# A change to a kernel

A Trainium2 kernel in Tile for eight cores. Each change is traced through the code before it is run; then its result is given, and at the end why.

## The inputs

From the reference program:

~~~python
kernel_name = 'mk_xattn_seq_d1_seqx_r4_6f484b'
~~~

The reference program's inputs, by name, type and shape, before any split over the cores:

~~~text
x: bfloat16 [16, 256, 256]
ctx_1024: bfloat16 [16, 256, 256]
L0_xattn_sa_wq: bfloat16 [256, 256]
L0_xattn_sa_bq: bfloat16 [256]
L0_xattn_sa_wk: bfloat16 [256, 256]
L0_xattn_sa_bk: bfloat16 [256]
L0_xattn_sa_wv: bfloat16 [256, 256]
L0_xattn_sa_bv: bfloat16 [256]
L0_xattn_sa_wo: bfloat16 [256, 256]
L0_xattn_sa_bo: bfloat16 [256]
L0_xattn_ca_wq: bfloat16 [256, 256]
L0_xattn_ca_bq: bfloat16 [256]
L0_xattn_ca_wk: bfloat16 [256, 256]
L0_xattn_ca_bk: bfloat16 [256]
L0_xattn_ca_wv: bfloat16 [256, 256]
L0_xattn_ca_bv: bfloat16 [256]
L0_xattn_ca_wo: bfloat16 [256, 256]
L0_xattn_ca_bo: bfloat16 [256]
L0_xattn_ln1_g: bfloat16 [256]
L0_xattn_ln1_b: bfloat16 [256]
L0_xattn_ln2_g: bfloat16 [256]
L0_xattn_ln2_b: bfloat16 [256]
L0_xattn_ln3_g: bfloat16 [256]
L0_xattn_ln3_b: bfloat16 [256]
L0_xattn_router_w: bfloat16 [256, 8]
L0_xattn_router_b: bfloat16 [8]
L0_xattn_e_w1: bfloat16 [8, 256, 1024]
L0_xattn_e_b1: bfloat16 [8, 1024]
L0_xattn_e_w2: bfloat16 [8, 1024, 256]
L0_xattn_e_b2: bfloat16 [8, 256]
~~~

## The kernel

This version passes the check below. Parts that the changes do not touch are left out, as marked.

~~~python
from concourse import bass, mybir
import concourse.tile as tile
from concourse.libnrt import PhysicalAddress, get_dma_mask_from_physical, logical_to_physical_core_id
from concourse.masks import make_identity
F32 = mybir.dt.float32
BF = mybir.dt.bfloat16
F16 = mybir.dt.float16
I32 = mybir.dt.int32
U32 = mybir.dt.uint32
ACT = mybir.ActivationFunctionType
ALU = mybir.AluOpType
AX = mybir.AxisListType
ET = mybir.EngineType
H, HD, D, FF, E = 16, 16, 256, 1024, 8
SHIFT = 20.0
REC_LO, REC_HI = 1e-30, 1e28
def input_shard_spec():
    c = ("core_a", "core_b", "hbm")
    return {"x": (c, None, None), "ctx_1024": (c, None, None)}
def kernel(tc, ins, outs):
    nc = tc.nc
    P = 128
    NT = 4
    T = NT * P
    NS = 2 * T
    out = outs[0]
    I = lambda n: ins["L0_xattn_" + n]
    import contextlib
    with contextlib.ExitStack() as st:
        cp = st.enter_context(tc.sbuf_pool(name="const", bufs=1))
        wk = st.enter_context(tc.sbuf_pool(name="work", bufs=2))
        aps = contextlib.ExitStack()
        pa = aps.enter_context(tc.psum_pool(name="psa", bufs=2))
        ident = cp.tile([P, P], BF, name="ident")
        make_identity(nc, ident[:])
        ones = cp.tile([P, P], BF, name="ones")
        nc.vector.memset(ones[:], 1.0)
        msk = cp.tile([P, 8], F32, name="msk")
# ... lines 39 to 43 left out
        mhalf = cp.tile([P, 2], F32, name="mhalf")
        nc.vector.memset(mhalf[:], -0.5)
        shiftc = cp.tile([P, 1], F32, name="shiftc")
        nc.vector.memset(shiftc[:], -SHIFT)
        e0 = cp.tile([P, P], BF, name="e0")
        nc.vector.memset(e0[:], 0.0)
        nc.vector.memset(e0[0:1, :], 1.0)
        def load_w(name, eng):
            t = cp.tile([P, 2, D], BF, name="w_" + name)
            eng.dma_start(out=t[:], in_=I(name).rearrange("(a p) f -> p a f", p=P))
            return t
        tload = cp.tile([1, 1], F32, name="tload")
        nc.scalar.activation(tload[:], shiftc[0:1, :], ACT.Exp)
        x_sb = cp.tile([P, NT, D], BF, name="in_x")
        c_sb = cp.tile([P, NT, D], BF, name="in_c")
        xv = ins["x"].rearrange("b (i p) d -> p b i d", p=P)
        cv = ins["ctx_1024"].rearrange("b (i p) d -> p b i d", p=P)
        W = {}
        bc = {}
        def load_bc(n, eng, width=D):
            t = cp.tile([P, width], BF, name="bc_" + n)
            eng.dma_start(out=t[:], in_=I(n)[:].partition_broadcast(P))
            bc[n] = t
        cols0 = cp.tile([6, P], BF, name="cols0")
        COLS_A = ("ca_bq", "ln1_g", "ln1_b", "ln2_g", "ln2_b")
        colsA = cp.tile([10, P], BF, name="colsA")
        colsB = cp.tile([64, P], BF, name="colsB")
        def load_col(t, j, n, eng):
            eng.dma_start(out=t[2 * j:2 * j + 2, :], in_=I(n).rearrange("(a p) -> a p", p=P))
        nc.sync.dma_start(out=x_sb[:, 0:2], in_=xv[:, 0])
        load_col(cols0, 1, "sa_bk", nc.scalar)
        W["sa_wk"] = load_w("sa_wk", nc.sync)
        load_col(cols0, 0, "sa_bq", nc.scalar)
        W["sa_wq"] = load_w("sa_wq", nc.sync)
        nc.scalar.dma_start(out=x_sb[:, 2:4], in_=xv[:, 1])
        W["sa_wv"] = load_w("sa_wv", nc.sync)
        load_bc("sa_bv", nc.sync)
        nc.sync.dma_start(out=c_sb[:, 0:2], in_=cv[:, 0])
        nc.sync.dma_start(out=c_sb[:, 2:4], in_=cv[:, 1])
        W["ca_wk"] = load_w("ca_wk", nc.sync)
        load_col(cols0, 2, "ca_bk", nc.sync)
        W["sa_wo"] = load_w("sa_wo", nc.sync)
        load_bc("sa_bo", nc.sync)
        rw = cp.tile([P, 2, E], BF, name="rw")
        b2 = cp.tile([E, D], BF, name="b2")
        W["ca_wq"], W["ca_wo"], W["ca_wv"] = (cp.tile([P, 2, D], BF, name="w_" + n) for n in ("ca_wq", "ca_wo", "ca_wv"))
        for n, w in (("ca_bv", D), ("ca_bo", D), ("ln3_g", D), ("ln3_b", D), ("router_b", E)):
            bc[n] = cp.tile([P, w], BF, name="bc_" + n)
        def load_rest():
            for j, n in enumerate(COLS_A):
                load_col(colsA, j, n, nc.sync)
            nc.sync.dma_start(out=W["ca_wq"][:], in_=I("ca_wq").rearrange("(a p) f -> p a f", p=P))
        def load_rest2():
            for n in ("ca_wv", "ca_wo"):
                nc.sync.dma_start(out=W[n][:], in_=I(n).rearrange("(a p) f -> p a f", p=P))
                if n == "ca_wv":
                    nc.sync.dma_start(out=bc["ca_bv"][:], in_=I("ca_bv")[:].partition_broadcast(P))
            for n in ("ca_bo", "router_b", "ln3_g", "ln3_b"):
                nc.sync.dma_start(out=bc[n][:], in_=I(n)[:].partition_broadcast(P))
            nc.sync.dma_start(out=rw[:], in_=I("router_w").rearrange("(a p) e -> p a e", p=P))
            nc.sync.dma_start(out=b2[:], in_=I("e_b2")[:, :])
            nc.sync.dma_start(out=colsB[:], in_=I("e_b1").rearrange("e (a p) -> (e a) p", p=P))
        w1 = [cp.tile([P, 2, FF], BF, name=f"w1_{e}") for e in range(E)]
        w2 = [cp.tile([P, 8, D], BF, name=f"w2_{e}") for e in range(E)]
        st.enter_context(tc.manual_schedule(engines={ET.PE, ET.Activation, ET.DVE, ET.Pool}))
        ident16 = cp.tile([P, P], F16, name="ident16")
        tri = cp.tile([P, P], BF, name="tri")
        iota_s = cp.tile([P, T], F16, name="iota_s")
        iota_e = cp.tile([P, E], F32, name="iota_e")
        sid = cp.tile([P, NS // P], F32, name="sid")
        def late_consts():
            nc.gpsimd.tensor_copy(ident16[:], ident[:])
            nc.gpsimd.affine_select(out=tri[:], in_=ones[:], compare_op=ALU.is_gt, fill=0.0,
                                    base=0, pattern=[[1, P]], channel_multiplier=-1)
            nc.gpsimd.iota(iota_s[:], pattern=[[1, T]], base=1, channel_multiplier=0,
                           allow_small_or_imprecise_dtypes=True)
            nc.gpsimd.iota(iota_e[:], pattern=[[1, E]], base=0, channel_multiplier=0,
                           allow_small_or_imprecise_dtypes=True)
            nc.gpsimd.iota(sid[:], pattern=[[P, NS // P]], base=1, channel_multiplier=1,
                           allow_small_or_imprecise_dtypes=True)
            nc.gpsimd.memset(Vc[:, :, :, HD:HD + 1], 1.0)
        cneg = cp.tile([P, 4, P], BF, name="cneg")
        nc.vector.memset(cneg[:], 0.0)
        nc.gpsimd.affine_select(out=cneg[:], in_=cneg[:], compare_op=ALU.is_ge, fill=-1.0e30, base=0,
                                pattern=[[0, 4], [1, P]], channel_multiplier=-1)
        colS = cp.tile([P, 6], F32, name="colS")
        colA = cp.tile([P, 10], F32, name="colA")
        colB = cp.tile([P, 64], F32, name="colB")
        CB = {n: 2 * j for j, n in enumerate(("sa_bq", "sa_bk", "ca_bk") + COLS_A)}
        def col(n, g):
            k = CB[n] + g
            return colS[:, k:k + 1] if k < 6 else colA[:, k - 6:k - 5]
        def cols_T(src, n, dst):
            ps = pa.tile([P, n], BF, name="pcol", tag="M")
            nc.tensor.transpose(ps[:], src, ident[:n, :n])
            nc.vector.tensor_copy(dst, ps[:])
        def pair_T(src, dst, b, act=False):
            ps = pa.tile([P, 2, 2, P], BF, name="tp", tag="M")
            for i in range(2):
                for a in range(2):
                    nc.tensor.transpose(ps[:, a, i, :], src[:, 2 * b + i, a * P:(a + 1) * P], ident[:])
            o = dst[:, :, b * 256:(b + 1) * 256]
            i = ps[:].rearrange("p a i t -> p a (i t)")
            if act:
                nc.scalar.copy(o, i)
            else:
                nc.vector.tensor_copy(o, i)
        def proj_T(wt, srcT, g, tsl, dst, bias, act=False):
            n = tsl.stop - tsl.start
            ps = pa.tile([P, 512], F32, name="pj", tag="M")
            for a in range(2):
                nc.tensor.matmul(ps[:, :n], lhsT=wt[:, a, g * P:(g + 1) * P], rhs=srcT[:, a, tsl],
                                 start=(a == 0), stop=(a == 1))
            if act:
                nc.scalar.activation(dst, ps[:, :n], ACT.Identity, bias=bias)
            else:
                nc.vector.tensor_scalar(out=dst, in0=ps[:, :n], scalar1=bias, scalar2=None, op0=ALU.add)
        def proj_V(wt, srcT, V, bv, b):
            ps = pa.tile([P, 2, D], F32, name="pv", tag="M")
            for i in range(2):
                for a in range(2):
                    nc.tensor.matmul(ps[:, i, :], lhsT=srcT[:, a, (2 * b + i) * P:(2 * b + i + 1) * P],
                                     rhs=wt[:, a, :], start=(a == 0), stop=(a == 1))
            nc.vector.tensor_tensor(out=V[:, 2 * b:2 * b + 2, :, 0:HD],
                                    in0=ps[:].rearrange("p i (h e) -> p i h e", h=H),
                                    in1=bv[:].rearrange("p (h e) -> p h e", h=H).unsqueeze(1).to_broadcast(
                                        [P, 2, H, HD]), op=ALU.add)
        att = contextlib.ExitStack()
        ap_ = att.enter_context(tc.sbuf_pool(name="attn", bufs=1))
        xT = ap_.tile([P, 2, T], BF, name="xT")
        cT = ap_.tile([P, 2, T], BF, name="cT")
        Qs = ap_.tile([P, 2, T], BF, name="Qs")
        Qc = ap_.tile([P, 2, T], BF, name="Qc")
        Kb = [ap_.tile([P, 2, T], BF, name=f"Kb{k}") for k in range(2)]
        Ks32 = ap_.tile([P, H, T // 2], F32, name="Ks")
        Ks = Ks32[:].bitcast(BF)
        Kc32 = ap_.tile([P, H, T // 2], F32, name="Kc")
        Kc = Kc32[:].bitcast(BF)
        Vs = ap_.tile([P, NT, H, HD + 1], BF, name="Vs")
        Vc = ap_.tile([P, NT, H, HD + 1], BF, name="Vc")
        x1T = ap_.tile([P, 2, T], BF, name="x1T")
        recs = cp.tile([P, 2 * NT, H], F32, name="recs")
        x2 = cp.tile([P, NT, D], BF, name="x2")
        x2T = cp.tile([P, 2, T], BF, name="x2T")
# ... lines 188 to 191 left out
        yst32 = [cp.tile([P, 2, T // 2], F32, name=f"yst{k}") for k in range(3)]
        yst = [t[:].bitcast(BF) for t in yst32]
        def mask_heads(b, heads, eng):
            c = slice(b * 256, b * 256 + 256)
            for h in heads:
                o, i, m = Ks[:, h, c], Kb[0][:, h // 8, c], msk[:, h % 8:h % 8 + 1]
                if eng is nc.vector:
                    eng.tensor_scalar(out=o, in0=i, scalar1=m, scalar2=None, op0=ALU.mult)
                else:
                    eng.tensor_tensor(out=o, in0=i, in1=m.to_broadcast([P, 256]), op=ALU.mult)
        def spread(K, kb, js, c):
            v = K.rearrange("p (g j) t -> p j g t", j=8)
            for j in js:
                r = slice(HD * j, HD * j + HD)
                nc.sync.dma_start(out=v[r, j, :, c], in_=kb[r, :, c])
        def load_experts():
            for e in range(E):
                nc.sync.dma_start(out=w1[e][:], in_=I("e_w1")[e].rearrange("(a p) f -> p a f", p=P))
                nc.sync.dma_start(out=w2[e][:], in_=I("e_w2")[e].rearrange("(a p) d -> p a d", p=P))
        ORDER = (1, 0, 3, 2)
        class Post:
            def __init__(self, i, O, wo, bo, res, g, bb, dstT, tail):
                self.__dict__.update(i=i, O=O, wo=wo, bo=bo, res=res, g=g, bb=bb, dstT=dstT, tail=tail,
                                     ps=None, mv=None)
                rec = recs[:, ORDER.index(i) + (0 if wo is W["sa_wo"] else NT), :]
                nc.vector.reciprocal(rec, O[:, :, HD])
                self.on = wk.tile([P, D], BF, name="on")
                nc.vector.tensor_tensor(out=self.on[:].rearrange("p (h e) -> p h e", h=H), in0=O[:, :, 0:HD],
                                        in1=rec.unsqueeze(2).to_broadcast([P, H, HD]), op=ALU.mult)
            def tr(self):
                self.oT = wk.tile([P, 2, P], BF, name="oT")
                ps = pa.tile([P, 2, P], BF, name="tp", tag="S" if self.tail else "M")
                for a in range(2):
                    nc.tensor.transpose(ps[:, a, :], self.on[:, a * P:(a + 1) * P], ident[:])
                nc.vector.tensor_copy(self.oT[:], ps[:])
            def pre(self):
                if self.ps is None:
                    self.ps = pa.tile([P, D], F32, name="pw", tag="O" if self.tail else "M")[:]
                nc.tensor.matmul(self.ps, lhsT=e0[:], rhs=bc[self.bo][:], start=True, stop=False)
                self.res(self.ps, self.i)
            def wo_(self):
# ... lines 233 to 236 left out
                if self.mv is None:
                    self.mv = wk.tile([P, 2], F32, name="mv", tag="mvt" if self.tail else "mv")
                    self.rstd = wk.tile([P, 1], F32, name="rstd", tag="rst" if self.tail else "rstd")
                stats = wk.tile([P, 6], F32, name="stats")
                if not self.tail:
                    r = wk.tile([P, D], F32, name="r", bufs=3)
# ... lines 243 to 249 left out
            def z_(self):
                self.z = wk.tile([P, D], BF, name="z")
                nc.vector.tensor_scalar(out=self.z[:], in0=self.ps, scalar1=self.mv[:, 0:1],
                                        scalar2=self.rstd[:], op0=ALU.subtract, op1=ALU.mult)
            def trz(self):
                if self.tail:
                    pss = [pa.tile([P, P], BF, name="tz", tag="S")[:] for a in range(2)]
                else:
                    t = pa.tile([P, 2, P], BF, name="tz", tag="M")
                    pss = [t[:, a, :] for a in range(2)]
                for a in range(2):
                    nc.tensor.transpose(pss[a], self.z[:, a * P:(a + 1) * P], ident[:])
                for a in range(2):
                    o = self.dstT[:, a, self.i * P:(self.i + 1) * P]
                    if self.tail and a == 0:
                        nc.scalar.activation(o, pss[a], ACT.Identity, bias=col(self.bb, a), scale=col(self.g, a))
                    else:
                        nc.vector.tensor_scalar(out=o, in0=pss[a], scalar1=col(self.g, a), scalar2=col(self.bb, a),
                                                op0=ALU.mult, op1=ALU.add)
        def res_sa(ps, i):
            nc.tensor.matmul(ps, lhsT=ident[:], rhs=x_sb[:, i, :], start=False, stop=False)
        def res_ca(ps, i):
            for a in range(2):
                nc.tensor.matmul(ps[:, a * P:(a + 1) * P], lhsT=x1T[:, a, i * P:(i + 1) * P], rhs=ident[:],
                                 start=False, stop=False)
        def q_ca(i):
            ps = pa.tile([P, 2, P], F32, name="pq", tag="M")
            for g in range(2):
                for a in range(2):
                    nc.tensor.matmul(ps[:, g, :], lhsT=W["ca_wq"][:, a, g * P:(g + 1) * P],
                                     rhs=x1T[:, a, i * P:(i + 1) * P], start=(a == 0), stop=(a == 1))
            for g in range(2):
                nc.vector.tensor_scalar(out=Qc[:, g, i * P:(i + 1) * P], in0=ps[:, g, :],
                                        scalar1=col("ca_bq", g), scalar2=None, op0=ALU.add)
        def warm(n):
            ps = pa.tile([P, 512], F32, name="warm", tag="S")
            for _ in range(n):
                nc.tensor.matmul(ps[:], lhsT=ident[:], rhs=w1[0][:, 0, 0:512], start=True, stop=True)
        lg = cp.tile([P, NT, E], F32, name="lg")
        mx = cp.tile([P, NT, 8], F32, name="mx")
        ix = cp.tile([P, NT, 8], U32, name="ix")
        def logits(i):
            plg = pa.tile([P, E], F32, name="plg", tag="M")
            for a in range(2):
                nc.tensor.matmul(plg[:], lhsT=x2T[:, a, i * P:(i + 1) * P], rhs=rw[:, a, :],
                                 start=(a == 0), stop=(a == 1))
            nc.vector.tensor_tensor(out=lg[:, i], in0=plg[:], in1=bc["router_b"][:], op=ALU.add)
            nc.vector.max(mx[:, i, :], lg[:, i, :])
            nc.vector.max_index(ix[:, i, :], mx[:, i, :], lg[:, i, :])
        def x2_rows(i, act=False):
            ps = pa.tile([P, 2, P], BF, name="tx", tag="M")
            for a in range(2):
                nc.tensor.transpose(ps[:, a, :], x2T[:, a, i * P:(i + 1) * P], ident[:])
            src = ps[:].rearrange("p a d -> p (a d)")
            if act:
                nc.scalar.copy(x2[:, i, :], src)
            else:
                nc.vector.tensor_copy(x2[:, i, :], src)
        PE_MASK = (1,)
        units = []
        for Q, K, V, causal in ((Qs, Ks, Vs, True), (Qc, Kc, Vc, False)):
            for i in ORDER:
                kts = (0,) if causal and i % 2 == 0 else (0, 1)
                nh = 8 // len(kts)
                for u in range(H // nh):
                    units.append((Q, K, V, causal, i, kts, range(u * nh, u * nh + nh)))
        NU = len(units)
        pt, Ot = {}, {}
        def scores(n):
            Q, K, V, causal, i, kts, heads = units[n]
            S = pa.tile([P, 1024], F32, name="S", tag="S")
            w = len(heads) * P
            by_pe = causal and i in PE_MASK
            if by_pe:
                for c in range((len(kts) - 1) * w, len(kts) * w, 512):
                    nc.tensor.matmul(S[:, c:c + 512], lhsT=ident[:], rhs=cneg[:].rearrange("p a q -> p (a q)"),
                                     start=True, stop=False, skip_group_check=True)
            for kt in kts:
                for j, h in enumerate(heads):
                    k0 = (i // 2) * 256 + kt * P
                    c = kt * w + j * P
                    nc.tensor.matmul(S[:, c:c + P], lhsT=K[:, h, k0:k0 + P],
                                     rhs=Q[:, h // 8, i * P:(i + 1) * P],
                                     start=not (by_pe and kt == kts[-1]), stop=True, skip_group_check=True)
            p = ap_.tile([P, len(kts), len(heads), P], BF, name="p", tag="p", bufs=6)
            pt[n] = p
            nc.scalar.activation(p[:].rearrange("p k h q -> p (k h q)"), S[:], ACT.Exp, bias=shiftc[:], scale=0.25)
        def causal_mask(n):
            Q, K, V, causal, i, kts, heads = units[n]
            if causal and i not in PE_MASK:
                pm = pt[n][:, len(kts) - 1]
                nc.gpsimd.affine_select(out=pm, in_=pm, compare_op=ALU.is_ge, fill=0.0, base=0,
                                        pattern=[[0, len(heads)], [1, P]], channel_multiplier=-1)
        def av(n):
            Q, K, V, causal, i, kts, heads = units[n]
            if heads[0] == 0:
                Ot[causal, i] = pa.tile([P, H * (HD + 1)], F32, name="o", tag="O")
            O = Ot[causal, i][:].rearrange("p (h e) -> p h e", h=H)
            p = pt.pop(n)
            for j, h in enumerate(heads):
                for kt in kts:
                    nc.tensor.matmul(O[:, h, :], lhsT=p[:, kt, j, :], rhs=V[:, 2 * (i // 2) + kt, h, :],
                                     start=(kt == 0), stop=(kt == kts[-1]))
            return O if heads[-1] == H - 1 else None
        def make_post(causal, i, O, tail=False):
            if causal:
                return Post(i, O, W["sa_wo"], "sa_bo", res_sa, "ln1_g", "ln1_b", x1T, tail)
            return Post(i, O, W["ca_wo"], "ca_bo", res_ca, "ln2_g", "ln2_b", x2T, tail)
        full = slice(0, T)
        b0, b1 = slice(0, 256), slice(256, 512)
        def pre_warm(n):
            t = pa.tile([P, P], F32, name="pw0", tag="S")
            for _ in range(n):
                nc.tensor.matmul(t[:], lhsT=ones[:], rhs=ones[:], start=True, stop=True)
        pre_warm(24)
        pair_T(x_sb, xT, 0)
        cols_T(cols0[0:4], 4, colS[:, 0:4])
        pre_warm(4)
        proj_T(W["sa_wk"], xT, 0, b0, Kb[0][:, 0, b0], col("sa_bk", 0), act=True)
        mask_heads(0, range(0, 4), nc.vector)
        proj_T(W["sa_wq"], xT, 0, b0, Qs[:, 0, b0], col("sa_bq", 0), act=True)
        proj_T(W["sa_wk"], xT, 1, b0, Kb[0][:, 1, b0], col("sa_bk", 1), act=True)
        scores(0)
        mask_heads(0, range(4, 8), nc.vector)
        proj_T(W["sa_wq"], xT, 1, b0, Qs[:, 1, b0], col("sa_bq", 1))
        pair_T(x_sb, xT, 1)
        mask_heads(0, range(8, 12), nc.vector)
        scores(1)
        proj_T(W["sa_wk"], xT, 0, b1, Kb[0][:, 0, b1], col("sa_bk", 0), act=True)
        proj_T(W["sa_wk"], xT, 1, b1, Kb[0][:, 1, b1], col("sa_bk", 1), act=True)
        spread(Ks, Kb[0], range(4, 8), b1)
        load_rest()
        todo = {n: [] for n in range(NU + 8)}
        early = {n: [] for n in range(NU + 8)}
        first = {n: [] for n in range(NU + 8)}
        def at(n, f, *args, **kw):
            todo[n].append(lambda: f(*args, **kw))
        ck = lambda g, b: (W["ca_wk"], cT, g, b, Kb[1][:, g, b], col("ca_bk", g))
        at(0, late_consts)
        at(0, mask_heads, 0, range(12, 16), nc.vector)
        at(0, proj_V, W["sa_wv"], xT, Vs, bc["sa_bv"], 0)
        at(1, mask_heads, 1, range(8, 12), nc.gpsimd)
        at(1, proj_T, W["sa_wq"], xT, 0, b1, Qs[:, 0, b1], col("sa_bq", 0))
        at(1, mask_heads, 1, range(0, 4), nc.vector)
        at(2, proj_T, W["sa_wq"], xT, 1, b1, Qs[:, 1, b1], col("sa_bq", 1))
        at(2, cols_T, cols0[:], 6, colS[:])
        at(3, pair_T, c_sb, cT, 0)
        at(4, proj_T, *ck(0, b0))
        at(5, proj_T, *ck(1, b0))
        at(5, spread, Kc, Kb[1], range(8), b0)
        at(5, load_rest2)
        at(6, cols_T, colsA[:], 10, colA[:])
        at(6, proj_V, W["sa_wv"], xT, Vs, bc["sa_bv"], 1)
        at(11, pair_T, c_sb, cT, 1)
        at(12, proj_T, *ck(0, b1))
        at(13, proj_T, *ck(1, b1))
        at(13, spread, Kc, Kb[1], range(8), b1)
        at(13, load_experts)
        at(12, proj_V, W["ca_wv"], cT, Vc, bc["ca_bv"], 0)
        at(16, proj_V, W["ca_wv"], cT, Vc, bc["ca_bv"], 1)
        for k in range(3):
            at(13 + k, nc.gpsimd.memset, yst32[k][:], 0.0)
        at(20, cols_T, colsB[:], 64, colB[:])
        def schedule_post(n, causal, i, O):
            post = make_post(causal, i, O)
            pl = lambda k, f, *a: first[n + k].append(lambda: f(*a))
            pl(1, post.tr)
            if causal and i == ORDER[0]:
                pl(2, post.wo_)
                pl(4, post.z_)
                pl(5, post.trz)
                early[n + 6].append(lambda: q_ca(i))
            elif causal and i == ORDER[1]:
                pl(3, post.wo_)
                pl(5, post.z_)
                pl(6, post.trz)
                early[n + 7].append(lambda: q_ca(i))
            elif causal:
                pl(2, post.wo_)
                pl(4, post.z_)
                pl(5, post.trz)
                pl(6, q_ca, i)
            else:
                k = 1 if i == ORDER[2] else 0
                pl(2, post.wo_)
                pl(4 - k, post.z_)
                pl(5 - k, post.trz)
                pl(6 - k, logits, i)
                pl(6 - k, x2_rows, i)
        def run_units():
            nxt = 0
            for n in range(NU):
                for f in early[n]:
                    f()
                if n + 2 < NU:
                    scores(n + 2)
                causal_mask(n)
                while nxt <= n - (2 if units[nxt][3] and units[nxt][4] not in PE_MASK else 1):
                    O = av(nxt)
                    if O is not None:
                        schedule_post(n, units[nxt][3], units[nxt][4], O)
                    nxt += 1
                for f in first[n] + todo[n]:
                    f()
        ixf = cp.tile([P, 2, NT], F32, name="ixf")
        M12 = cp.tile([P, 2, NT, E], BF, name="M12")
        C12 = cp.tile([P, 2, NT, E], BF, name="C12")
        M = cp.tile([P, NT, E], BF, name="M")
        C = cp.tile([P, NT, E], BF, name="C")
        ex = cp.tile([P, NT, 8], F32, name="ex")
        toti = cp.tile([1, 2, E], I32, name="toti")
        sme = cp.tile([P, NT], F32, name="sme")
        dp = cp.tile([P, NT], F32, name="dp")
        p1 = cp.tile([P, NT, E], F32, name="p1")
        tot = cp.tile([P, E], F32, name="tot")
        ie_b = iota_e[:].unsqueeze(1).unsqueeze(1).to_broadcast([P, 2, NT, E])
        ix_b = ixf[:].unsqueeze(3).to_broadcast([P, 2, NT, E])
        def routing():
            nc.vector.tensor_copy(ixf[:], ix[:, :, 0:2].rearrange("p i k -> p k i"))
            nc.vector.tensor_tensor(out=M12[:], in0=ie_b, in1=ix_b, op=ALU.is_equal)
            nc.vector.tensor_tensor(out=M[:], in0=M12[:, 0], in1=M12[:, 1], op=ALU.add)
            nc.gpsimd.tensor_tensor(out=ex[:], in0=mx[:], in1=mx[:, :, 0:1].to_broadcast([P, NT, 8]),
                                    op=ALU.subtract)
            nc.scalar.activation(ex[:], ex[:], ACT.Exp)
            ptot = pa.tile([P, 2, E], F32, name="ptot", tag="M")
            for i in range(NT):
                nc.tensor.matmul(ptot[:, 0, :], lhsT=ones[:], rhs=M[:, i], start=(i == 0), stop=(i == NT - 1))
            ppos = pa.tile([P, NT, E], F32, name="ppos", tag="M")
            for i in range(NT):
                for j in range(i + 1):
                    nc.tensor.matmul(ppos[:, i, :], lhsT=(tri if j == i else ones)[:], rhs=M[:, j, :],
                                     start=(j == 0), stop=(j == i))
            nc.vector.tensor_tensor(out=C12[:], in0=ie_b, in1=ix_b, op=ALU.is_gt)
            nc.vector.tensor_scalar(out=toti[:, 0, :], in0=ptot[0:1, 0, :], scalar1=1.0, scalar2=float(T),
                                    op0=ALU.max, op1=ALU.min)
            nc.vector.tensor_tensor(out=C[:], in0=C12[:, 0], in1=C12[:, 1], op=ALU.add)
            nc.vector.tensor_reduce(out=sme[:], in_=ex[:], axis=AX.X, op=ALU.add)
            nc.vector.tensor_tensor(out=dp[:], in0=ex[:, :, 1], in1=ex[:, :, 0], op=ALU.subtract)
            nc.vector.scalar_tensor_tensor(out=p1[:], in0=ppos[:], scalar=1.0, in1=M[:],
                                           op0=ALU.add, op1=ALU.mult)
            nc.vector.reciprocal(sme[:], sme[:])
            nc.vector.tensor_tensor(out=dp[:], in0=dp[:], in1=sme[:], op=ALU.mult)
            nc.scalar.activation(dp[:], dp[:], ACT.Exp)
            poff = pa.tile([P, E], F32, name="poff", tag="M")
            for i in range(NT):
                nc.tensor.matmul(poff[:], lhsT=ones[:], rhs=C[:, i], start=(i == 0), stop=(i == NT - 1))
            return poff
        def routing_end(poff):
            nc.vector.tensor_copy(tot[:], poff[:])
            nc.vector.tensor_scalar(out=toti[:, 1, :], in0=poff[0:1, :], scalar1=0.0, scalar2=float(NS),
                                    op0=ALU.max, op1=ALU.min)
            nc.vector.tensor_scalar(out=toti[:, 1, E - 1:E], in0=poff[0:1, E - 1:E], scalar1=float(NS - T),
                                    scalar2=float(NS), op0=ALU.max, op1=ALU.min)
        okt = cp.tile([P, 2 * NT * H], BF, name="okt")
        ok1 = cp.tile([P, 2 * NT * H], BF, name="ok1")
        bad = cp.tile([1, 1], I32, name="bad")
        low = cp.tile([1, 1], F32, name="low")
        def guard(lo, hi):
            r = recs[:, lo:hi, :].rearrange("p i h -> p (i h)")
            o = okt[:, lo * H:hi * H]
            nc.gpsimd.tensor_scalar(out=ok1[:, lo * H:hi * H], in0=r, scalar1=REC_LO, scalar2=None, op0=ALU.is_ge)
            nc.gpsimd.tensor_scalar(out=o, in0=r, scalar1=REC_HI, scalar2=None, op0=ALU.is_le)
            nc.gpsimd.tensor_tensor(out=o, in0=o, in1=ok1[:, lo * H:hi * H], op=ALU.mult)
        def guard_mm():
            pg = pa.tile([1, 2 * NT * H], F32, name="pg", tag="S")
            nc.tensor.matmul(pg[:], lhsT=ones[:, 0:1], rhs=okt[:], start=True, stop=True)
            return pg
        def guard_flag(pg):
            nc.vector.tensor_reduce(out=low[:], in_=pg[:], axis=AX.X, op=ALU.min)
            nc.vector.tensor_scalar(out=bad[:], in0=low[:], scalar1=P - 0.5, scalar2=None, op0=ALU.is_lt)
        def exact():
            cmask = ex_.tile([P, 3 * P], F32, name="cmask")
# ... lines 522 to 524 left out
            for Q, K, V, wo, bo, g_, b_, dstT, causal in (
                    (Qs, Ks, Vs, W["sa_wo"], "sa_bo", "ln1_g", "ln1_b", x1T, True),
                    (Qc, Kc, Vc, W["ca_wo"], "ca_bo", "ln2_g", "ln2_b", x2T, False)):
                with tc.For_i(0, NT, 1) as k:
                    i = (k + ORDER[-1] + 1) % NT
                    q0 = i * P
                    b = i // 2
                    qt = ex_.tile([P, 2, P], BF, name="qt")
                    nc.vector.tensor_copy(qt[:], Q[:, :, bass.ds(q0, P)])
                    on = ex_.tile([P, D], BF, name="on_x")
                    with tc.For_i(0, 8, 1) as j:
                        kj = ex_.tile([P, 2, 2 * P], BF, name="kj")
                        kv = K.rearrange("p (g r) t -> p g (r t)", g=2)
                        nc.vector.tensor_copy(kj[:], kv[:, :, bass.ds(j * T + b * (2 * P), 2 * P)])
                        vj = ex_.tile([P, 2, 2, HD + 1], BF, name="vj")
# ... lines 540 to 544 left out
                        S = pa.tile([P, 2, 2 * P], F32, name="Sx", tag="S")
                        for g in range(2):
                            nc.tensor.matmul(S[:, g, :], lhsT=qt[:, g, :], rhs=kj[:, g, :], start=True, stop=True)
                        sc = ex_.tile([P, 2, 2 * P], F32, name="sc")
                        nc.vector.tensor_scalar(out=sc[:], in0=S[:], scalar1=0.25, scalar2=None, op0=ALU.mult)
                        if causal:
                            for g in range(2):
                                nc.vector.tensor_tensor(out=sc[:, g], in0=sc[:, g],
                                                        in1=cmask[:, bass.ds(P - (i % 2) * P, 2 * P)], op=ALU.add)
                        top = ex_.tile([P, 2], F32, name="top")
# ... lines 555 to 557 left out
                        pb = ex_.tile([P, 2, 2 * P], BF, name="pb")
                        nc.scalar.activation(pb[:], sc[:], ACT.Exp)
                        pT_ = pa.tile([P, 2, 2, P], BF, name="pT", tag="M")
# ... lines 561 to 563 left out
                        pT = ex_.tile([P, 2, 2, P], BF, name="pTs")
                        nc.vector.tensor_copy(pT[:], pT_[:])
                        O = pa.tile([P, 2, HD + 1], F32, name="ox", tag="M")
# ... lines 567 to 570 left out
                        rec = ex_.tile([P, 2], F32, name="rec_x")
# ... lines 572 to 575 left out
                    oT = ex_.tile([P, 2, P], BF, name="oT_x")
                    tp = pa.tile([P, 2, P], BF, name="tp_x", tag="M")
# ... lines 578 to 580 left out
                    ps = pa.tile([P, D], F32, name="pw_x", tag="M")
                    nc.tensor.matmul(ps[:], lhsT=e0[:], rhs=bc[bo][:], start=True, stop=False)
                    if causal:
                        xr = ex_.tile([P, D], BF, name="xr")
                        nc.vector.tensor_copy(xr[:], x_sb[:].rearrange("p i d -> p (i d)")[:, bass.ds(i * D, D)])
                        nc.tensor.matmul(ps[:], lhsT=ident[:], rhs=xr[:], start=False, stop=False)
                    else:
                        x1 = ex_.tile([P, 2, P], BF, name="x1")
# ... lines 589 to 594 left out
                    stats = ex_.tile([P, 6], F32, name="stats_x")
                    mv = ex_.tile([P, 2], F32, name="mv_x")
                    rstd = ex_.tile([P, 1], F32, name="rstd_x")
                    nc.vector.bn_stats(stats[:], ps[:])
                    nc.vector.bn_aggr(mv[:], stats[:])
                    nc.vector.tensor_scalar(out=rstd[:], in0=mv[:, 1:2], scalar1=1e-5, scalar2=None, op0=ALU.add)
                    nc.gpsimd.tensor_tensor(out=rstd[:], in0=rstd[:], in1=mhalf[:, 0:1], op=ALU.pow)
                    z = ex_.tile([P, D], BF, name="z_x")
                    nc.vector.tensor_scalar(out=z[:], in0=ps[:], scalar1=mv[:, 0:1], scalar2=rstd[:],
                                            op0=ALU.subtract, op1=ALU.mult)
                    tz = pa.tile([P, 2, P], BF, name="tz_x", tag="M")
                    for a in range(2):
                        nc.tensor.transpose(tz[:, a, :], z[:, a * P:(a + 1) * P], ident[:])
                    y = ex_.tile([P, 2, P], BF, name="y_x")
                    for a in range(2):
                        nc.vector.tensor_scalar(out=y[:, a, :], in0=tz[:, a, :], scalar1=col(g_, a),
                                                scalar2=col(b_, a), op0=ALU.mult, op1=ALU.add)
                    nc.vector.tensor_copy(dstT[:, :, bass.ds(q0, P)], y[:])
                    if causal:
                        pq = pa.tile([P, 2, P], F32, name="pq_x", tag="M")
                        qn = ex_.tile([P, 2, P], BF, name="qn")
                        for g in range(2):
                            for a in range(2):
                                nc.tensor.matmul(pq[:, g, :], lhsT=W["ca_wq"][:, a, g * P:(g + 1) * P],
                                                 rhs=y[:, a, :], start=(a == 0), stop=(a == 1))
                            nc.vector.tensor_scalar(out=qn[:, g, :], in0=pq[:, g, :], scalar1=col("ca_bq", g),
                                                    scalar2=None, op0=ALU.add)
                        nc.vector.tensor_copy(Qc[:, :, bass.ds(q0, P)], qn[:])
                    else:
                        plg = pa.tile([P, E], F32, name="plg_x", tag="M")
                        for a in range(2):
                            nc.tensor.matmul(plg[:], lhsT=y[:, a, :], rhs=rw[:, a, :], start=(a == 0),
                                             stop=(a == 1))
                        lgx = ex_.tile([P, E], F32, name="lgx")
                        mxx = ex_.tile([P, 8], F32, name="mxx")
                        ixx = ex_.tile([P, 8], U32, name="ixx")
                        nc.vector.tensor_tensor(out=lgx[:], in0=plg[:], in1=bc["router_b"][:], op=ALU.add)
                        nc.vector.max(mxx[:], lgx[:])
                        nc.vector.max_index(ixx[:], mxx[:], lgx[:])
                        nc.vector.tensor_copy(mx[:].rearrange("p i k -> p (i k)")[:, bass.ds(i * 8, 8)], mxx[:])
                        nc.vector.tensor_copy(ix[:].rearrange("p i k -> p (i k)")[:, bass.ds(i * 8, 8)], ixx[:])
                        px = pa.tile([P, 2, P], BF, name="px_x", tag="M")
                        for a in range(2):
                            nc.tensor.transpose(px[:, a, :], y[:, a, :], ident[:])
                        nc.vector.tensor_copy(x2[:].rearrange("p i d -> p (i d)")[:, bass.ds(i * D, D)],
                                              px[:].rearrange("p a d -> p (a d)"))
            nc.vector.tensor_copy(last.on[:], on[:])
            last.tr()
            last.wo_()
        why = "flags, counts and offsets are clamped on the vector engine before the load"
        at(NU - 1, guard, 0, 2 * NT - 1)
        run_units()
        O = av(NU - 1)
        last = make_post(False, ORDER[-1], O, tail=True)
        guard(2 * NT - 1, 2 * NT)
        for f in first[NU] + todo[NU]:
            f()
        last.tr()
        pg = guard_mm()
        guard_flag(pg)
        last.wo_()
        for n in range(NU + 1, NU + 8):
            for f in first[n] + todo[n]:
                f()
        redo = nc.values_load(bad[0:1, 0:1], min_val=0, max_val=1, skip_runtime_bounds_check_because=why)
        with tc.sbuf_pool(name="exact", bufs=1) as ex_:
            with tc.If(redo != 0, preferred_fallthrough_block=False):
                exact()
        warm(2)
        last.z_()
        last.trz()
        logits(ORDER[-1])
        x2_rows(ORDER[-1], act=True)
        warm(2)
        poff = routing()
        routing_end(poff)
        warm(3)
        att.close()
        rt = st.enter_context(tc.sbuf_pool(name="route", bufs=1, reuse_waits="tile"))
        def regs(eng, row):
            _, vals = nc.values_load_multi_w_load_instructions(
                toti[0:1, row, :], engines=[eng], min_val=0 if row else 1, max_val=NS if row else T,
                skip_runtime_bounds_check_because=why)
            return vals
        cnt_pe = regs(ET.PE, 0)
        cnt_act = regs(ET.Activation, 0)
        cnt_dve = regs(ET.DVE, 0)
        shp = {}
        def shape_regs(e):
            r = nc.tensor.shape_register(e)
            nc.tensor.move_shape([r], [[(1, cnt_pe[e])]])
            a = nc.scalar.shape_register(e)
            nc.scalar.move_shape([a], [[(1, cnt_act[e])]])
            v = nc.vector.shape_register(e)
            nc.vector.move_shape([v], [[(1, cnt_dve[e])]])
            shp[e] = (r, a, v)
        NST = NS // P
        yT = rt.tile([P, 2, NS + T], BF, name="yT")
        sel, pd, xg, hT, py = {}, {}, {}, {}, {}
        def open_pp():
            aps.close()
            return st.enter_context(tc.psum_pool(name="psm", bufs=2, reuse_waits="tile"))
        def make_sel(e):
            v = shp[e][2]
            sel[e] = wk.tile([P, NT, T], BF, name="sel", tag="sel", bufs=2)
            for i in range(NT):
                nc.vector.tensor_scalar(out=sel[e][:, i, :].shape_from_register(v),
                                        in0=iota_s[:].shape_from_register(v),
                                        scalar1=p1[:, i, e:e + 1], scalar2=None, op0=ALU.is_equal)
        def disp_mm(e, a, i):
            r = shp[e][0]
            if i == 0:
                pd[e, a] = pp.tile([P, 512], F32, name=f"pd{a}", tag=f"D{a}", bufs=1)
            nc.tensor.matmul(pd[e, a][:].shape_from_register(r), lhsT=x2[:, i, a * P:(a + 1) * P],
                             rhs=sel[e][:, i, :].shape_from_register(r), start=(i == 0), stop=(i == NT - 1))
        def disp_cp(e, a):
            v = shp[e][2]
            xg[e, a] = wk.tile([P, T], BF, name=f"xg{a}", tag=f"xg{a}", bufs=2)
            nc.vector.tensor_copy(xg[e, a][:].shape_from_register(v), pd[e, a][:].shape_from_register(v))
        def l1(e, ft):
            r, a_, _ = shp[e]
            if ft == 0:
                hT[e] = wk.tile([P, 8, T], BF, name="hT", tag="hT", bufs=2)
            ps = pp.tile([P, 512], F32, name="ph", tag="M", bufs=4)
            for a in range(2):
                nc.tensor.matmul(ps[:, :].shape_from_register(r), lhsT=w1[e][:, a, ft * P:(ft + 1) * P],
                                 rhs=xg[e, a][:].shape_from_register(r), start=(a == 0), stop=(a == 1))
            nc.scalar.activation(hT[e][:, ft, :].shape_from_register(a_), ps[:, :].shape_from_register(a_),
                                 ACT.Gelu, bias=colB[:, e * 8 + ft:e * 8 + ft + 1])
        def l2(e, ft):
            r = shp[e][0]
            if ft == 0:
                py[e] = pp.tile([P, 2, 512], F32, name="py", tag="S", bufs=1)
            for a in range(2):
                nc.tensor.matmul(py[e][:, a, :].shape_from_register(r), lhsT=w2[e][:, ft, a * P:(a + 1) * P],
                                 rhs=hT[e][:, ft, :].shape_from_register(r), start=(ft == 0), stop=(ft == 7))
        def y_out(e):
            a_ = shp[e][1]
            for a in range(2):
                nc.scalar.activation(yst[e % 3][:, a, :].shape_from_register(a_),
                                     py[e][:, a, :].shape_from_register(a_), ACT.Copy)
        def y_place(e):
            nc.vector.tensor_copy(yT[:, :, bass.ds(off_last if e == E - 1 else off_dve[e], T)], yst[e % 3])
        Comb = rt.tile([P, NST, T], BF, name="Comb")
        def comb_parts(s, eng):
            c0 = rt.tile([P, 2, T], BF, name="c0", tag="c0" if eng is nc.vector else "c1", bufs=2)
            yield eng.tensor_scalar(out=c0[:], in0=srow[:], scalar1=sid[:, s:s + 1], scalar2=None, op0=ALU.is_equal)
            yield eng.tensor_tensor(out=c0[:], in0=c0[:], in1=wrow[:], op=ALU.mult)
            yield eng.tensor_tensor(out=Comb[:, s, :], in0=c0[:, 0], in1=c0[:, 1], op=ALU.add)
        def row(src, idn, dst, k):
            ps = pp.tile([P, 512], F32, name="prow", tag="M", bufs=4)
            for i in range(NT):
                nc.tensor.matmul(ps[:, i * P:(i + 1) * P], lhsT=src[:, k, i:i + 1].to_broadcast([P, P]),
                                 rhs=idn[:], start=True, stop=True)
            nc.vector.tensor_copy(dst[:, k, :], ps[:])
# ... lines 750 to 757 left out
        make_sel(1)
        off_dve = regs(ET.DVE, 1)
        off_last = nc.values_load(toti[0:1, 1, E - 1:E], engines=[ET.DVE], min_val=NS - T, max_val=NS,
                                  skip_runtime_bounds_check_because=why)
        for e in range(2, E):
            shape_regs(e)
        wts = rt.tile([P, 2, NT], F32, name="wts")
        wd2 = rt.tile([P, 2, NT, E], F32, name="wd2")
        wd = rt.tile([P, NT, E], BF, name="wd")
        sm = rt.tile([P, 2, NT, E], F32, name="sm")
        slot = rt.tile([P, 2, NT], F32, name="slot")
        wts16 = rt.tile([P, 2, NT], BF, name="wts16")
        slot16 = rt.tile([P, 2, NT], F16, name="slot16")
        srow = rt.tile([P, 2, T], F16, name="srow")
        wrow = rt.tile([P, 2, T], BF, name="wrow")
        wdT = rt.tile([E, NT, P], BF, name="wdT")
        p2 = rt.tile([P, NT, E], F32, name="p2")
        def prep():
            nc.vector.tensor_scalar(out=wts[:, 0], in0=dp[:], scalar1=1.0, scalar2=None, op0=ALU.add)
            nc.vector.reciprocal(wts[:, 0], wts[:, 0])
            nc.vector.tensor_tensor(out=wts[:, 1], in0=dp[:], in1=wts[:, 0], op=ALU.mult)
            nc.vector.tensor_copy(wts16[:], wts[:])
            nc.gpsimd.tensor_tensor(out=p2[:], in0=p1[:], in1=tot[:].unsqueeze(1).to_broadcast([P, NT, E]),
                                    op=ALU.add)
            nc.gpsimd.tensor_tensor(out=sm[:], in0=M12[:], in1=p2[:].unsqueeze(1).to_broadcast([P, 2, NT, E]),
                                    op=ALU.mult)
            nc.gpsimd.tensor_tensor(out=wd2[:], in0=M12[:], in1=wts[:].unsqueeze(3).to_broadcast([P, 2, NT, E]),
                                    op=ALU.mult)
            nc.gpsimd.tensor_tensor(out=wd[:], in0=wd2[:, 0], in1=wd2[:, 1], op=ALU.add)
        def prep2():
            nc.vector.tensor_reduce(out=slot[:], in_=sm[:], axis=AX.X, op=ALU.add)
            nc.vector.tensor_copy(slot16[:], slot[:])
        def prep_wd():
            pwt = pp.tile([E, NT, P], BF, name="pwt", tag="M", bufs=4)
            for i in range(NT):
                nc.tensor.transpose(pwt[:, i, :], wd[:, i, :], ident[:])
            nc.vector.tensor_copy(wdT[:], pwt[:])
        ysb = rt.tile([P, NST, D], BF, name="ysb")
        pc = {}
        def y_rows(s):
            ps = pp.tile([P, 2, P], BF, name="pyt", tag=f"D{s % 2}", bufs=1)
            for a in range(2):
                nc.tensor.transpose(ps[:, a, :], yT[:, a, s * P:(s + 1) * P], ident[:])
            psv = ps[:].rearrange("p a d -> p (a d)")
            if s % 2:
                nc.vector.tensor_copy(ysb[:, s, :], psv)
            else:
                nc.scalar.copy(ysb[:, s, :], psv)
        def combine_head(i):
            pc[i] = pp.tile([P, 512], F32, name="pc", tag="M", bufs=4)[:, :D]
            nc.tensor.matmul(pc[i], lhsT=ident[:], rhs=x2[:, i, :], start=True, stop=False)
            nc.tensor.matmul(pc[i], lhsT=wdT[:, i, :], rhs=b2[:], start=False, stop=False)
        def combine(i, tiles):
            for s in tiles:
                nc.tensor.matmul(pc[i], lhsT=Comb[:, s, i * P:(i + 1) * P], rhs=ysb[:, s, :],
                                 start=False, stop=(s == NST - 1))
# ... lines 814 to 818 left out
        for e in range(E + 1):
            for ft in range(8):
                if e + 1 < E and ft < 4:
                    for k in (2 * ft, 2 * ft + 1):
                        disp_mm(e + 1, k // 4, k % 4)
# ... lines 824 to 827 left out
                if e >= 1:
                    for g in L2_AT.get(ft, ()):
                        l2(e - 1, g)
                if e >= 2 and combs and ft == 3:
                    cur = comb_parts(combs.pop(0), nc.vector)
                    next(cur)
                if ft == 4 and e + 2 < E:
                    make_sel(e + 2)
                if ft in (5, 6) and e >= 2:
                    next(cur, None)
                if ft == 5 and e == 0:
                    prep()
                if ft == 7 and e == 0:
                    prep2()
                if e == 1 and ft in (1, 3):
                    row(slot16, ident16, srow, ft // 2)
                if e == 1 and ft in (5, 7):
                    row(wts16, ident, wrow, (ft - 5) // 2)
                if e >= 2 and ft in (1, 5):
                    next(pool_c, None)
                if ft == 6 and e == 2:
                    prep_wd()
                if e == E and ft < NT:
                    combine_head(ft)
                if e == E and ft >= 4:
                    y_rows(ft - 4)
            if e >= 1:
# ... lines 855 to 865 left out
        mine = [rt.tile([P, D], BF, name=f"mine{i}") for i in range(NT)]
        every = [rt.tile([P, 8, D], BF, name=f"every{i}") for i in range(NT)]
        ov = out.rearrange("(r b) (i p) d -> p r (b i) d", r=8, p=P)
        def send_tile(cc, k):
            for arm in tc.SwitchCoreId([ET.Pool, ET.SP]):
                rank = arm.logical % 8
                def phys(r):
                    return logical_to_physical_core_id(arm.logical - rank + r, arm.node_id_4, trn_type="TRN2")
                if rank == 0:
# ... lines 875 to 878 left out
                    nc.sync.dma_start(out=ov[:, 1:8, k, :], in_=every[k][:, 1:8, :])
                else:
                    to = phys(0)
                    pa = PhysicalAddress.from_phys(to, node_id=arm.node_id_4)
                    cc.remote_dma(every[k][:, rank, :], mine[k][:], remote_sem=cc.sems[k], pid=pa.pnc,
                                  routing_id=pa.rid, dma_engine_mask=get_dma_mask_from_physical(arm.pa.phys, to))
        with tc.collective(replica_groups=[list(range(8))], shared_outs=[t[:] for t in every], sems=NT) as cc:
            mv3, rs3, tmp3 = {}, {}, {}
            for i in range(NT + 1):
                k = i - 1
                if i < NT:
                    ps = pc[i]
                    combine(i, range(half, NST))
                    st3 = wk.tile([P, 6], F32, name="st3")
                    nc.vector.bn_stats(st3[:], ps)
                    mv3[i] = wk.tile([P, 2], F32, name="mv3")
                    rs3[i] = wk.tile([P, 1], F32, name="rs3")
                    tmp3[i] = rt.tile([P, D], F32, name="tmp3", bufs=2)
# ... lines 897 to 909 left out
~~~

## The check

Each version is built for the chip and then run in the instruction-level simulator with its race detector on. The run must end, and the outputs must be finite and agree with the reference within bounds. A version can fail by a data race, a semaphore race, a deadlock, NaN or inf, wrong values, a read of memory that it has not written, or a refusal by the build. The simulator fills memory that was never written with NaN and refuses most reads of bytes that still belong to an earlier tile. Tile gives a tile its slot at its first write; tiles of one tag take their slots in the order in which the code first writes them, while other ready work may be reordered; a deadlock over slots is found when the kernel is built.

## Change 1, to the kernel above

~~~diff
--- before.py
+++ after.py
@@ -105,7 +105,6 @@
             nc.sync.dma_start(out=colsB[:], in_=I("e_b1").rearrange("e (a p) -> (e a) p", p=P))
         w1 = [cp.tile([P, 2, FF], BF, name=f"w1_{e}") for e in range(E)]
         w2 = [cp.tile([P, 8, D], BF, name=f"w2_{e}") for e in range(E)]
-        st.enter_context(tc.manual_schedule(engines={ET.PE, ET.Activation, ET.DVE, ET.Pool}))
         ident16 = cp.tile([P, P], F16, name="ident16")
         tri = cp.tile([P, P], BF, name="tri")
         iota_s = cp.tile([P, T], F16, name="iota_s")
@@ -412,30 +411,16 @@
         at(20, cols_T, colsB[:], 64, colB[:])
         def schedule_post(n, causal, i, O):
             post = make_post(causal, i, O)
-            pl = lambda k, f, *a: first[n + k].append(lambda: f(*a))
-            pl(1, post.tr)
-            if causal and i == ORDER[0]:
-                pl(2, post.wo_)
-                pl(4, post.z_)
-                pl(5, post.trz)
-                early[n + 6].append(lambda: q_ca(i))
-            elif causal and i == ORDER[1]:
-                pl(3, post.wo_)
-                pl(5, post.z_)
-                pl(6, post.trz)
-                early[n + 7].append(lambda: q_ca(i))
-            elif causal:
-                pl(2, post.wo_)
-                pl(4, post.z_)
-                pl(5, post.trz)
-                pl(6, q_ca, i)
+            pl = lambda f, *a: first[n + 1].append(lambda: f(*a))
+            pl(post.tr)
+            pl(post.wo_)
+            pl(post.z_)
+            pl(post.trz)
+            if causal:
+                pl(q_ca, i)
             else:
-                k = 1 if i == ORDER[2] else 0
-                pl(2, post.wo_)
-                pl(4 - k, post.z_)
-                pl(5 - k, post.trz)
-                pl(6 - k, logits, i)
-                pl(6 - k, x2_rows, i)
+                pl(logits, i)
+                pl(x2_rows, i)
         def run_units():
             nxt = 0
             for n in range(NU):
@@ -660,6 +645,7 @@
         with tc.sbuf_pool(name="exact", bufs=1) as ex_:
             with tc.If(redo != 0, preferred_fallthrough_block=False):
                 exact()
+        st.enter_context(tc.manual_schedule(engines={ET.PE, ET.Activation, ET.DVE, ET.Pool}))
         warm(2)
         last.z_()
         last.trz()
~~~

### Trace

1. The diff, hunk by hunk.
 - Hunk 1 removes `st.enter_context(tc.manual_schedule(...))` ahead of `ident16`. Everything from there up to `exact()` is now ordered by the Tile scheduler. It adds no buffer.
 - Hunk 2 rewrites `schedule_post`. `tr`, `wo_`, `z_`, `trz`, then `q_ca` or `logits` and `x2_rows`, all go to `first[n + 1]`. The use of `early` goes. PSUM tags touched are "M" (tp, pw, tz, pq, plg, tx), each one bank. SBUF touched includes `on`, `oT`, `z`, `x1T`, `x2T`, `Qc`, `lg`, `mx`, `ix`, `x2`, and the column table `colA` through `col(...)`.
 - Hunk 3 enters the same manual schedule after the `tc.If` block and before `warm(2)`.

2. Unit numbers. `ORDER = (1, 0, 3, 2)`. Causal i=1 has kts (0, 1), nh=4, hence units 0-3. i=0 has one kt, nh=8, units 4-5. i=3 is units 6-9, i=2 is 10-11. The cross part has four units per i: 12-15, 16-19, 20-23, 24-27. NU=28.

3. When each post is made. The loop is `while nxt <= n - (2 if units[nxt][3] and units[nxt][4] not in PE_MASK else 1)`, with `PE_MASK = (1,)`.
 - Units 0-3 have lag 1: av(0) at n=1, av(3) at n=4, so `schedule_post(4, True, 1, O)`.
 - Units 4-5 have lag 2: av(5) at n=7, post at 7.
 - av(9) runs at n=11 and av(11) at n=13.
 - Cross: av(15) at n=16, av(19) at n=20, av(23) at n=24. av(27) is made outside the loop.
 The new code therefore emits post bodies at n = 5, 8, 12, 14, 17, 21, 25.

4. PSUM slots. Does emitting a whole post at once jam tag "M" with 2 slots? Order of M tiles in one post: tp (freed by the copy to `oT`), pw, tz, pq. When tz is first written, tp is gone and at most pw lives, which `z_` reads before the transposes in `trz` need `z`. The body of `wo_` is partly left out, so whether pw leaves PSUM sooner is not visible; even held to `z_`, two slots suffice. Each user of M is consumed before a third is demanded. Tag "S" is two banks times two, "O" one bank times two, "M" one times two: 4 + 2 + 2 = 8 banks, unaltered. No cycle here.

5. Removed manual schedule: do any waits go with it? The order list goes, but read/write tracking and slot allocation do not depend on it. Tracking follows code order, so a reader depends on the writes emitted before it. The question for each moved read is thus whether its writer comes earlier in code.

6. Operands of the first post, emitted in `first[5]` at iteration n=5.
 - `tr`: `on` is written in the constructor at n=4, `ident` at the top. Good.
 - `pre`: `e0`, `bc["sa_bo"]` (loaded before the schedule), `x_sb` through `res_sa`. Good.
 - `wo_`: `W["sa_wo"]` is loaded up front. Its tail is unseen.
 - `z_`: `self.ps`, `mv`, `rstd`, made by the same post. Good as far as printed.
 - `trz`: for i=1, not tail, `nc.vector.tensor_scalar(out=o, in0=pss[a], scalar1=col(self.g, a), scalar2=col(self.bb, a), ...)` with g="ln1_g", bb="ln1_b".

7. Where do those scalars lie? `CB = {n: 2 * j ...}` over ("sa_bq", "sa_bk", "ca_bk", "ca_bq", "ln1_g", "ln1_b", "ln2_g", "ln2_b"): "ca_bq" is 6, "ln1_g" is 8, "ln1_b" is 10. `col` returns `colA[:, k - 6:k - 5]` for k ≥ 6, so `ln1_g` is columns 2-3 and `ln1_b` columns 4-5 of `colA`. `q_ca(1)` next reads `col("ca_bq", g)`, columns 0-1 of `colA`.

8. Who writes `colA`? The tile is made by `colA = cp.tile([P, 10], F32, name="colA")`, with no memset printed. Its one printed writer is `at(6, cols_T, colsA[:], 10, colA[:])`, which puts `nc.tensor.transpose` and `nc.vector.tensor_copy(dst, ps[:])` in `todo[6]`. `load_rest()` fills `colsA`, the row form, before the loop; it does not fill `colA`. The other early `cols_T` calls, `cols_T(cols0[0:4], 4, colS[:, 0:4])` and `at(2, cols_T, cols0[:], 6, colS[:])`, write `colS`.

9. Emission order by hand.
 - n=4: av(3), post made, `first[4] + todo[4]`.
 - n=5: `scores(7)`, causal mask, then `first[5]`: tr, wo_, z_, trz, q_ca(1). Then `todo[5]`: proj_T, spread, load_rest2.
 - n=6: `first[6]` is empty, then `todo[6]`: the only write of `colA`.
 So `trz` and `q_ca(1)` precede the write by a whole iteration. In the earlier version the same `trz` was `pl(5, ...)`, iteration 9, and `q_ca` was in `early[10]`, both after 6. Could the free scheduler move the copy ahead of the reads? The read is earlier in code, so the later write is a write-after-read and must follow it. The freedom gained in hunk 1 does not mend it. The omitted lines 188-191 follow the allocation of `x2T` and lead to `yst32`; what they hold is not shown.

10. The remaining places.
 - Post at 8 (i=0) and later read `colA` after n=6. Good.
 - `q_ca` deadlines: Qc for i=1 at 5 before scores(12) at n=10; i=0 at 8 before scores(16) at n=14; i=3 at 12 before scores(20) at n=18; i=2 at 14 before scores(24) at n=22. All in order.
 - Cross posts at 17, 21, 25 read `rw`, `router_b`, `ca_bo`, loaded in `load_rest2` at n=5. Good.
 - `W["ca_wq"]` comes from `load_rest()` before the loop. Good.
 - Hunk 3: `last.z_` and `last.trz` stay in code after `last.wo_`, so their inputs are written earlier.

11. Forecast. The certain fault is the VectorE read of `colA` columns 2-5 at n=5, then columns 0-1 in `q_ca(1)`, ahead of its sole printed write at n=6, on every schedule. It is met as a read of unwritten memory, before any NaN could travel to an output. A build refusal of a tile read without a slot is the lesser alternative; PSUM slots and the other moved reads hold.

Verdict before the run: it reads memory that it has not written, or goes out of bounds (chance of passing: 4 in 100).

### Result

The version read memory that it had not written, or went out of bounds.

~~~text
concourse.bass_interp.WorkerFailure: Worker process crashed during simulation: 1 (exit code 1), 2 (exit code 1), 3 (exit code 1), 4 (exit code 1), 5 (exit code 1), 6 (exit code 1), 7 (exit code 1), 8 (exit code 1)
Worker 1 raised RuntimeError: Attempt to read data for sbuf tensor colA_186 (id: 58) accessed memory that's uninitialized
(The other workers' errors are in this exception's `raised`, and on stderr.)
~~~

## Trying a fix

Steps 8 and 9 found this fault: the message's `colA_186` is the tile whose only printed write is `at(6, cols_T, colsA[:], 10, colA[:])`, while `first[5]` already reads it in `trz` and `q_ca(1)`. With the readers left in `first[5]`, the repair has to emit that write before them; `todo[4]` does so, and `load_rest()` has filled `colsA` by then.

~~~diff
--- before.py
+++ after.py
@@ -398,5 +398,5 @@
         at(5, spread, Kc, Kb[1], range(8), b0)
         at(5, load_rest2)
-        at(6, cols_T, colsA[:], 10, colA[:])
+        at(4, cols_T, colsA[:], 10, colA[:])
         at(6, proj_V, W["sa_wv"], xT, Vs, bc["sa_bv"], 1)
         at(11, pair_T, c_sb, cT, 1)
~~~

`todo[4]` is emitted before `first[5]`, so every read of `colA` follows its write and waits for it. The `pcol` tile under tag "M" is consumed at once by its copy, so two slots still suffice. Other reads moved forward, of `W["ca_wq"]`, `rw` and `bc`, come after their loads in code. The remaining risk is a second fault, over the freely ordered region and the later manual schedule, which the first fault hid. Chance of passing: 77 in 100.

The patched version passed the check.

The run confirms that `at(4, ...)` suffices: every read of `colA` now follows its write and finds real data, and no other fault showed behind it. It says nothing of a chip, where the patched version was not run. The patch cures the fault and keeps the compact posts. It gives up only the later place of one transpose and copy. A direct call after `load_rest()` would also precede the reads.

## Why change 1 failed

Tile takes dependencies from the access history, in code order. A write emitted after a read becomes one that must follow it, so the scheduler cannot bring it forward to supply that read. Before the change the delays in `schedule_post`, `pl(5, post.trz)` and `early[n + 6]`, kept both readers behind the write.

The order would be wrong on a chip too: it scales and shifts tile 1 with whatever bytes the column table held. Not run on a chip.

The trace in hindsight. Steps 8 and 9 decided it, and they hold: they compare the iteration of the sole printed write with that of the first readers. Recounted, the posts are made at 4, 7, 11, 13, 16, 20 and 24, as step 3 needs, and the bank sum of 8 in step 4 agrees.

Step 6 leaned on the partly unseen `wo_`, and step 9 noted the omitted lines after `x2T`. The message settles the second: those lines give the table no earlier value that covers the read. Step 4's slot argument is supported by the patched version, which keeps the compact posts and builds.

To carry over. When work moves to an earlier iteration, list every constant table it reads, the column tables reached through helpers such as `col` included, and check that each table's write is emitted before the read, within one iteration too: here `first[n]` runs before `todo[n]`. Tile orders accesses by the order in which the running code emits them and does not fetch a later write for an earlier read.
